# A change to a kernel

A Trainium2 kernel in raw Bass for eight cores. Each change is traced through the code before it is run; then its result is given, and at the end why.

## The inputs

From the reference program:

~~~python
kernel_name = 'mk_conv_seq_d4_conv_nhwc256_r4_e3513c'
~~~

The reference program's inputs, by name, type and shape, before any split over the cores:

~~~text
x: float32 [8, 56, 56, 64]
L0_conv_w_theta: float32 [64, 32]
L0_conv_b_theta: float32 [32]
L0_conv_w_phi: float32 [64, 32]
L0_conv_b_phi: float32 [32]
L0_conv_w_g: float32 [64, 32]
L0_conv_b_g: float32 [32]
L0_conv_w_out: float32 [32, 64]
L0_conv_b_out: float32 [64]
L1_conv_Wq: float32 [64, 64]
L1_conv_Wk: float32 [64, 64]
L1_conv_Wv1: float32 [64, 64]
L1_conv_Wv2: float32 [64, 64]
L1_conv_Wo: float32 [64, 64]
L1_conv_W1: float32 [64, 128]
L1_conv_b1: float32 [128]
L1_conv_W2: float32 [128, 64]
L1_conv_b2: float32 [64]
L1_conv_g_agg: float32 [64]
L1_conv_be_agg: float32 [64]
L1_conv_g_out: float32 [64]
L1_conv_be_out: float32 [64]
L2_conv_wqkv1: float32 [384, 64]
L2_conv_a1: float32 [1, 16]
L2_conv_g1: float32 [64]
L2_conv_b1: float32 [64]
L2_conv_wqkv2: float32 [384, 64]
L2_conv_a2: float32 [1, 16]
L2_conv_g2: float32 [64]
L2_conv_b2: float32 [64]
L2_conv_wqkv3: float32 [384, 64]
L2_conv_a3: float32 [1, 16]
L2_conv_g3: float32 [64]
L2_conv_b3: float32 [64]
L2_conv_wqkv4: float32 [384, 64]
L2_conv_a4: float32 [1, 16]
L2_conv_g4: float32 [64]
L2_conv_b4: float32 [64]
L2_conv_proj_w: float32 [64, 320]
L2_conv_proj_b: float32 [64]
L2_conv_gp: float32 [64]
L2_conv_bp: float32 [64]
L2_conv_edge_skel: int32 [2, 49]
L2_conv_edge_cay: int32 [2, 120]
L3_conv_w1: float32 [2, 8, 8, 8]
L3_conv_b1: float32 [2, 8, 8]
L3_conv_w2: float32 [2, 8, 8, 8]
L3_conv_b2: float32 [2, 8, 8]
~~~

## The kernel

This version passes the check below. Parts that the changes do not touch are left out, as marked.

~~~python
from contextlib import ExitStack
import numpy as np
import concourse.bass as bass
from concourse import mybir
F32 = mybir.dt.float32
BF16 = mybir.dt.bfloat16
ALU = mybir.AluOpType
ACT = mybir.ActivationFunctionType
AX = mybir.AxisListType
CORES = 8
B, H, W, C = 1, 56, 56, 64
N = H * W
P = 128
def on_chip(nc, ctx, signals, stage):
    def buffer(name, shape, dt=F32):
        return ctx.enter_context(nc.sbuf_tensor(f"{stage}_{name}", shape, dt))
    def semaphore(name):
        return signals.enter_context(nc.semaphore(f"{stage}_{name}"))
    return buffer, semaphore, ctx.enter_context(nc.psum_tensor(f"{stage}_banks", [P, 8, 512], F32))
def shifted(ap, offset, dims):
    return bass.AP(ap.tensor, ap.offset + offset, [list(ap.ap[0])] + [list(d) for d in dims])
def wait_for(engine, signal, value):
    if value > 0:
        engine.wait_ge(signal, value)
X_FIRST = 8
X_PARTS = (2, 4)
def load_rows(queue, dst, x, first, rest):
    ROW, NT = 64, H // 2
    pixel = lambda u, t, rows, tiles: bass.AP(x.tensor, x.offset + (2 * t + u) * W * C, [[C, rows], [2 * W * C, tiles], [1, C]])
    for u in range(2):
        queue.dma_start(dst[ROW * u:ROW * u + ROW, 0:X_FIRST, :], pixel(u, 0, ROW, X_FIRST)).then_inc(first, 16)
    queue.dma_start(dst[0:ROW, X_FIRST:NT, :], pixel(0, X_FIRST, ROW, NT - X_FIRST)).then_inc(rest, 16)
# ... lines 33 to 40 stand in the diff
    ROW = 64
    NQ = 8 * W
    QC = N // NQ
    PER = NQ // TT
    KT = [P] * (N // P) + [N % P]
# ... lines 46 to 79 stand in the diff
    def emptied(n):
        e = OWNER[JOBS[n][0]]
        return e, sum(OWNER[what] == e for what, _ in JOBS[:n + 1])
# ... lines 83 to 89 stand in the diff
        projected = [sb("theta", [P, N]), sb("phi", [P, N])]
        less, ones_b = sb("less", [LESS, N], BF16), sb("ones_b", [LESS, P], BF16)
        g = sb("g", [P, NK, A])
        part, nmax, left = sb("part", [TT, PER, QC]), sb("nmax", [TT, PER]), sb("left", [TT, 2, PER])
        nmax_cols = sb("nmax_cols", [TT, PER, 2, D], BF16)
        probs = sb("probs", [P, 4, NQ])
        warm = sb("warm", [P, 512], BF16)
        y = sb("y", [64 + A, 2, PER * 2, ROW])
        rec = sb("rec", [P, NT])
# ... lines 99 to 105 stand in the diff
        score_mm, probs_ready, pv_done = sem("score_mm"), sem("probs_ready"), sem("pv_done")
# ... lines 107 to 115 stand in the diff
            load_later(sp)
        @block.tensor
        def _(pe):
            on_bank = {}
            def free(bank):
                if bank in on_bank:
                    e, count = emptied(on_bank[bank])
                    pe.wait_ge(out_of[e], count)
            def side_job(n):
                what, m = JOBS[n]
                bank = ps[:, BANK[n], :]
                free(BANK[n])
                on_bank[BANK[n]] = n
                if what == "T" and m == 0:
                    pe.wait_ge(ident_in, 16)
                    pe.wait_ge(x_first, 16 * X_PARTS[0])
                if what == "T" and m == X_FIRST // PER:
                    pe.wait_ge(x_rest, 16 * X_PARTS[1])
                if what == "T":
                    for k in range(PER):
                        mm = pe.transpose(bank[0:C, k * P:(k + 1) * P], x_in[:, m * PER + k, :], ident[:, :])
# ... lines 137 to 151 stand in the diff
                    c, kc, t = m
                    pe.wait_ge(act_out, max(emptied(AT["P", (THETA, c)])[1], emptied(AT["P", (PHI, kc)])[1]))
                    r, q = D * GROUP[n], c * NQ + t * TT
                    mm = pe.matmul(bank[0:TT, 0:NQ], projected[THETA][r:r + D, q:q + TT], projected[PHI][r:r + D, kc * NQ:(kc + 1) * NQ], start=True, stop=True)
                if what == "R":
                    pe.wait_ge(nmax_ready, m + 1)
                    if m == 0:
                        pe.wait_ge(cleared, CLEARED)
                        pe.wait_ge(ident_b_made, 1)
                    for t in range(PER):
                        mm = pe.matmul(bank[0:LESS, t * TT:(t + 1) * TT], nmax_cols[:, t, :, :].rearrange("q r d -> q (r d)")[:, 0:LESS], ident_b[0:TT, 0:TT], start=True, stop=True)
                if what == "Y":
                    pe.wait_ge(y_ready, m + 1)
                    for k in range(PER):
                        mm = pe.matmul(bank[:, k * (C + 1):(k + 1) * (C + 1)], y[:, m % 2, 2 * k:2 * k + 2, :].rearrange("p r w -> p (r w)"), wo[:, :], start=True, stop=True)
                mm.then_inc(side_mm, 1)
            def at_of(c, m):
                return ps[0:KT[m], S_BANKS[tile_of(c, m) % 3], 0:NQ]
            def scores(n):
                c, u = n // PAIRS, n % PAIRS
                cols = slice(c * NQ, (c + 1) * NQ)
                if u == 0:
                    pe.wait_ge(act_out, emptied(AT["P", (THETA, c)])[1])
                if n == 0:
                    pe.wait_ge(act_out, emptied(AT["P", (PHI, QC - 1)])[1])
                for m in pair(u):
                    i = tile_of(c, m)
                    if i < 3:
                        free(S_BANKS[i])
                    else:
                        pe.wait_ge(probs_ready, i - 2)
                    r = D * (m % 2)
                    pe.matmul(at_of(c, m), projected[PHI][r:r + D, m * P:m * P + KT[m]], projected[THETA][r:r + D, cols], start=True, stop=False)
            def less_maxima(n):
                c, u = n // PAIRS, n % PAIRS
                if u == 0:
                    pe.wait_ge(act_out, emptied(AT["R", c])[1])
                for m in pair(u):
                    r = D * (m % 2)
                    pe.matmul(at_of(c, m), ones_b[r:r + PIECES, 0:KT[m]], less[r:r + PIECES, c * NQ:(c + 1) * NQ], start=False, stop=True).then_inc(score_mm, 1)
            def values(n):
# ... lines 193 to 199 stand in the diff
                    pe.wait_ge(y_ready, c - 1)
                for m in pair(u):
# ... lines 202 to 214 stand in the diff
                jobs = list(range(at, at + len(beside[n])))
                at += len(jobs)
                if n + 1 < UNITS:
                    scores(n + 1)
                for j in jobs[:2]:
                    side_job(j)
                if n + 1 < UNITS:
                    less_maxima(n + 1)
                if n < UNITS:
                    values(n)
                for j in jobs[2:]:
                    side_job(j)
# ... lines 227 to 242 stand in the diff
                if what in "TPGR":
                    act.wait_ge(side_mm, n + 1)
                if what == "T":
                    act.activation(xT[0:C, m * NQ:(m + 1) * NQ].rearrange("p (r w) -> p r w", w=W),
                                   bank[0:C, :].rearrange("p (r w) -> p r w", w=ROW)[:, :, 0:W], ACT.Copy).then_inc(act_out, 1)
                if what == "P":
                    which, c = m
# ... lines 250 to 260 stand in the diff
            for n in range(UNITS + 1):
                if n < UNITS:
                    c, u = n // PAIRS, n % PAIRS
                    for m in pair(u):
                        i = tile_of(c, m)
                        act.wait_ge(score_mm, i + 1)
                        if i >= 4:
                            act.wait_ge(pv_done, unit_of(i - 4) + 1)
                        act.activation(probs[0:KT[m], i % 4, :], ps[0:KT[m], S_BANKS[i % 3], 0:NQ], ACT.Exp).then_inc(probs_ready, 1)
                if n:
                    for _ in beside[n - 1]:
                        side_job(at)
                        at += 1
            for _ in beside[UNITS]:
                side_job(at)
                at += 1
# ... lines 277 to 291 stand in the diff
                what, m = JOBS[n]
                if what == "A":
                    c, kc, t = m
                    dve.wait_ge(side_mm, n + 1)
                    dve.tensor_reduce(part[:, t, kc:kc + 1], ps[0:TT, BANK[n], 0:NQ], AX.X, ALU.max).then_inc(dve_out, 1)
                    if (kc, t) == (QC - 1, PER - 1):
                        dve.wait_ge(dve_out, emptied(n)[1])
                        maxima(c)
                if what == "Y":
                    tokens_out(m, n)
            def maxima(c):
                STEPS = 5
                dve.tensor_reduce(nmax[:, :], part[:, :, :], AX.X, ALU.max, negate=True).then_inc(nmax_step, 1)
                rest = nmax[:, :]
                for n in range(PIECES):
                    dve.wait_ge(nmax_step, c * STEPS + 2 * n + 1)
                    ins = dve.tensor_copy(nmax_cols[:, :, :, n], rest.unsqueeze(2).broadcast_to([TT, PER, 2]))
                    if n == PIECES - 1:
                        ins.then_inc(nmax_ready, 1)
                        break
                    ins.then_inc(nmax_step, 1)
                    dve.wait_ge(nmax_step, c * STEPS + 2 * n + 2)
                    dve.tensor_tensor(left[:, n, :], rest, nmax_cols[:, :, 0, n], ALU.subtract).then_inc(nmax_step, 1)
                    rest = left[:, n, :]
            def sums_out(c):
                dve.wait_ge(pv_done, (c + 1) * PAIRS)
                for r in (0, 64):
                    ins = dve.tensor_copy(y[r:r + A, c % 2, :, 0:W], ps[r:r + A, 6 + c % 2, 0:NQ].rearrange("p (r w) -> p r w", w=W))
                ins.then_inc(y_ready, 1)
            def tokens_out(c, n):
                pt = ps[:, BANK[n], 0:PER * (C + 1)].rearrange("p (k a) -> p k a", a=C + 1)
                ts = slice(c * PER, (c + 1) * PER)
# ... lines 324 to 326 left out
                dve.tensor_tensor(o[:, ts, :], pt[:, :, 0:C], rec[:, ts].unsqueeze(2).broadcast_to([P, PER, C]), ALU.mult).then_inc(dve_out, 1)
                dve.wait_ge(dve_out, emptied(n)[1])
                dve.tensor_tensor(o[:, ts, :], o[:, ts, :], x_in[:, ts, :], ALU.add).then_inc(out_ready, 1)
            for n in range(len(early)):
                side_job(n)
            at = len(early)
            for n in range(UNITS + 1):
                if n == (QC - 1) * PAIRS + 4:
                    make_later(dve)
                if n and n % PAIRS == 0:
                    sums_out(n // PAIRS - 1)
                for _ in beside[n]:
                    side_job(at)
                    at += 1
        @block.gpsimd
        def _(pool):
            pool.memset(xT[C:C + 1, :], 1.0).then_inc(ones_made, 1)
            pool.wait_ge(ones_made, 1)
            clear_later(pool)
def triangle_stage(nc, signals, tokens, turned_or_nodes, k):
    HEADS, DK = 8, 8
    HH = HEADS // 2
    ROW = 64
    TT = 2 * ROW
# ... lines 351 to 355 left out
    GR = 4
    IIS = H // GR
    UI = 8
    NU = H // UI
# ... lines 360 to 362 left out
    UNITS = 2 * NU
    T_PER = -(-H // 4 // NU)
    PREP_BANKS = (0, 1, 6, 7)
    S_BANKS = (2, 3, 4, 5)
# ... lines 367 to 369 left out
    GT = T2 // 2
# ... lines 371 to 374 left out
    ident, smask, qmask, wk, wq, wv, wo, w1, w2, b1c, rows, ones = (k[n] for n in ("ident", "smask", "qmask", "wk", "wq", "wv", "wo", "w1", "w2", "b1c", "rows", "ones"))
    with ExitStack() as ctx:
        sb, sem, ps = on_chip(nc, ctx, signals, "tri")
        x_t = tokens
        third = turned_or_nodes
        xT = third[0:C, :]
        S = sb("S", [P, HH + 1, JP, W])
# ... lines 382 to 397 left out
        A = [S[:, HH - p, 0:IIS, :].rearrange("p j l -> p (j l)") for p in range(HH)]
# ... lines 399 to 404 left out
        pads_cleared, v1s_cleared, woz_made = sem("pads_cleared"), sem("v1s_cleared"), sem("woz_made")
        prep_mm, prep_act, prep_dve = sem("prep_mm"), sem("prep_act"), sem("prep_dve")
        s_mm, s_act, s_dve = sem("s_mm"), sem("s_act"), sem("s_dve")
        mx_done, sub_done, exp_done = sem("mx_done"), sem("sub_done"), sem("exp_done")
        t_mm, t_out, v1s_done = sem("t_mm"), sem("t_out"), sem("v1s_done")
        dve_unit, pool_unit, dve_used, pool_used = sem("dve_unit"), sem("pool_unit"), sem("dve_used"), sem("pool_used")
        sum_mm, rsum_done, pair_done = sem("sum_mm"), sem("rsum_done"), sem("pair_done")
        wo_mm, wo_out, y_mm, ln = sem("wo_mm"), sem("wo_out"), sem("y_mm"), sem("ln")
        centred, squared, var_ready, log_ready, rstd_ready = (sem(n) for n in ("centred", "squared", "var_ready", "log_ready", "rstd_ready"))
        h_ready, hT_mm, hT_out, hid_mm, hid_out, f_mm, out_ready = (sem(n) for n in (
# ... lines 415 to 418 left out
        PREP = [("T", c) for c in range(NC)] + [(what, c) for c in range(NC) for what in "KQ"] + [("V1", c) for c in range(NC)] + [("V2", c) for c in range(NC)]
# ... lines 420 to 440 left out
        def _(pe):
            def emptied(n):
                e, count = prepared(n)
                pe.wait_ge(prep_by[e], count)
            def prepare(n):
                what, c = PREP[n]
# ... lines 447 to 468 left out
            for j in range(H):
                n = j // 2
                if j % 2 == 0 and n >= len(S_BANKS):
                    e, count = s_emptied(n - len(S_BANKS))
                    pe.wait_ge(s_by[e], count)
# ... lines 474 to 490 left out
            for e in ("act", "dve"):
                pe.wait_ge(s_by[e], S_BY.count(e))
# ... lines 493 to 573 left out
        def keys_queries(engine, e):
            for what, c in PREP:
                if what in "KQ" and PREP_BY[what](c) == e:
# ... lines 577 to 579 left out
                    for m in range(HH if what == "K" else 2):
                        if what == "K":
                            ins = scaled_copy(engine, e, km[:, slot(m), cols], pt, smask[:, m:m + 1])
                        else:
                            ins = scaled_copy(engine, e, qT[:, m, cols], pt, qmask[:, m:m + 1])
                    ins.then_inc(prep_by[e], 1)
        def scores_out(engine, e):
            for n in range(H // 2):
                if S_BY[n] == e:
# ... lines 589 to 591 left out
                    ins = engine.activation(to, src, ACT.Copy) if e == "act" else engine.tensor_copy(to, src)
                    ins.then_inc(s_by[e], 1)
        @block.scalar
        def _(act):
# ... lines 596 to 599 left out
            for c in range(NC):
                act.activation(xT[:, c * CH:(c + 1) * CH].rearrange("p (r w) -> p r w", w=W),
                               taken(("T", c))[0:C, :].rearrange("p (r w) -> p r w", w=ROW)[:, :, 0:W], ACT.Copy).then_inc(prep_act, 1)
            keys_queries(act, "act")
            scores_out(act, "act")
            for c in range(NC):
                act.activation(v1p[:, 8 * c:8 * c + 8, :], taken(("V1", c)).rearrange("p (k c) -> p k c", c=C), ACT.Copy).then_inc(prep_act, 1)
# ... lines 607 to 611 left out
            for c in range(NC):
                pt = taken(("V2", c))
                for d2 in range(2):
                    src = pt[64 * d2:64 * d2 + 64, :].rearrange("p (l h q d) -> p h q l d", l=8, h=HEADS, d=2)
                    for h2_ in range(2):
                        hs = slice(4 * h2_, 4 * h2_ + 4)
                        ins = act.activation(v2s[64 * d2:64 * d2 + 64, hs, :, 8 * c:8 * c + 8].rearrange("p h q l -> p (h q) l"),
                                             src[:, hs, :, :, d2].rearrange("p h q l -> p (h q) l"), ACT.Copy)
                ins.then_inc(prep_act, 1)
            act.wait_ge(v1s_cleared, 1)
            for p in range(HH):
                for tj in range(H // 4):
                    act.wait_ge(t_mm, p * (H // 4) + tj + 1)
                    for s in (1, 0):
                        ins = act.activation(turned(p, s)[:, :, 4 * tj:4 * tj + 4],
                                             ps[:, tj % 2, :].rearrange("p (l s n) -> p s n l", l=4, s=2)[:, s], ACT.Copy)
                    ins.then_inc(t_out, 1)
                for s in (1, 0):
# ... lines 630 to 632 left out
                    for d2 in range(2):
                        r0 = 64 * d2
                        ins = act.activation(shifted(v1s[s][r0:r0 + 64, 0, 0, :], s * DK + d2, [[4 * DK * (s + 1), H], [DK * (s + 1) + 2, 4]]),
                                             shifted(v1p[r0:r0 + 64, 0, :], (s * HH + p) * DK + d2, [[C, H], [2, 4]]), ACT.Copy)
                    ins.then_inc(v1s_done, 1)
                if p + 1 < HH:
                    exponentials(p + 1)
            for n in range(4):
                hf, gp = n // 2, n % 2
                act.wait_ge(wo_mm, n + 1)
                for m in range(2):
                    ins = act.activation(shifted(yT[0:C, :], (2 * gp + m + hf * (IIS // 2) * GR) * ROW, [[GR * ROW, IIS // 2], [1, W]]),
                                         ps[64 * m:64 * m + C, n % 2, 0:HC].rearrange("p (i l) -> p i l", l=W), ACT.Copy)
                ins.then_inc(wo_out, 1)
# ... lines 647 to 659 left out
            for h_ in range(2):
# ... lines 661 to 665 left out
                for c in cs:
                    a, b = FT[c]
                    act.wait_ge(hT_mm, c + 1)
                    act.activation(hT[0:C, a * TT:b * TT], ps[0:C, c % 2, 0:(b - a) * TT], ACT.Copy).then_inc(hT_out, 1)
# ... lines 670 to 681 left out
        def _(pool):
# ... lines 683 to 699 left out
            for g in range(GR):
                pool.tensor_copy(woz[32 * g:32 * g + 32, g, :, :], wo[32 * g:32 * g + 32, :, :]).then_inc(woz_made, 1)
        @block.vector
        def _(dve):
            def maxima(p):
                dve.tensor_reduce(mx[:, p % 2, :], S[:, slot(p), 0:H, :].rearrange("q j l -> q l j"), AX.X, ALU.max).then_inc(mx_done, 1)
            def less_maxima(p):
                dve.wait_ge(mx_done, p + 1)
                dve.tensor_tensor(S[:, slot(p), 0:H, :], S[:, slot(p), 0:H, :], mx[:, p % 2, :].unsqueeze(1).broadcast_to([P, H, W]), ALU.subtract).then_inc(sub_done, 1)
# ... lines 709 to 719 left out
            for e in ("act", "dve"):
                dve.wait_ge(s_by[e], S_BY.count(e))
# ... lines 722 to 744 left out
            def step(ins):
                nonlocal steps
                ins.then_inc(ln, 1)
                steps += 1
            def spread(src, dst, half_):
# ... lines 750 to 755 left out
                dve.tensor_tensor(dst[:, ts, :], src[:, ts, :], stat[:, 1, ts].unsqueeze(2).broadcast_to([P, T2, C]), ALU.add).then_inc(centred, 1)
# ... lines 757 to 802 left out
def triangle_constants(nc, ctx, signals, a, nodes):
    DK, HH, GR = 8, 4, 4
    SCALE = 1.0 / float(DK) ** 0.5
    buffer = lambda name, shape: ctx.enter_context(nc.sbuf_tensor(f"tri_{name}", shape, F32))
    sem = lambda name: signals.enter_context(nc.semaphore(f"tri_{name}"))
# ... lines 808 to 813 left out
    loaded, cleared, made = sem("loaded"), sem("cleared"), sem("made")
    w = lambda name: a["L1_conv_" + name]
    CLEARED = 5
    LOADS = 4 + 6 + 2 * GR + 3 + 2 * 2
    def load(queue):
        n = 0
        queue.wait_ge(cleared, CLEARED)
# ... lines 821 to 834 left out
    def clear(pool):
        for n, (dst, value) in enumerate(((k["mask"][:, :], 0.0), (wide[:, :, :], 0.0), (k["rows"][:, :, :], 0.0), (k["wo"][:, :, :], 0.0), (nodes, 0.0))):
            pool.memset(dst, value).then_inc(cleared, 1)
            pool.wait_ge(cleared, n + 1)
    def make(dve):
        dve.memset(k["ones"][:, :, :], 0.0).then_inc(made, 1)
        dve.wait_ge(made, 1)
# ... lines 842 to 844 left out
        dve.tensor_tensor(k["smask"][:, :], k["mask"][:, 0:HH], k["mask"][:, HH:2 * HH], ALU.add).then_inc(made, 1)
        dve.tensor_reduce(k["qmask"][:, :], k["mask"][:, :].rearrange("p (s h) -> p s h", s=2), AX.X, ALU.add)
        dve.wait_ge(made, 2)
        dve.tensor_scalar(k["smask"][:, :], k["smask"][:, :], SCALE, None, ALU.mult)
    return k, load, clear, make
def graph_stage(nc, signals, nodes, tokens, ident, k_):
    L = 4
    HEADS, DH = 8, 8
    EPS = 1e-5
    STREAMS = 2
# ... lines 855 to 862 left out
    GT = 7
    NG = T2 // GT
    PAIRS = T2 // 2
# ... lines 866 to 887 left out
    LK = STREAMS * L
    with ExitStack() as ctx:
        sb, sem, ps = on_chip(nc, ctx, signals, "gat")
        wqk_, wvp_, wlast, ablk, rows, half, one, gat, scat = (k_[n] for n in ("wqk", "wvp", "wlast", "ablk", "rows", "half", "one", "gather", "scatter"))
        xa = nodes.rearrange("p (k n t c) -> p k n t c", k=STREAMS, n=2, c=C)
        X, acc = xa[:, :, 0], xa[:, :, 1]
        xT = sb("xT", [P, STREAMS, PAIRS, P])
# ... lines 895 to 907 left out
        cleared = sem("cleared")
        spare_rows_zero = sem("spare_rows_zero")
        x_new = sem("x_new")
        xg_mm, xg_out, z_mm, az_done, expz_done, lnz_done, z_done, s_mm = (sem(n) for n in ("xg_mm", "xg_out", "z_mm", "az_done", "expz_done", "lnz_done", "z_done", "s_mm"))
        smax_done, s_sub, s_exp = sem("smax_done"), sem("s_sub"), sem("s_exp")
        turn_mm, proj_mm, xT_out, v2_out, acc_done = (sem(n) for n in ("turn_mm", "proj_mm", "xT_out", "v2_out", "acc_done"))
        st_mm, st_out, sig_mm, sig_done, v2g_mm, msg_done, agg_mm, agg_done = (
            sem(n) for n in ("st_mm", "st_out", "sig_mm", "sig_done", "v2g_mm", "msg_done", "agg_mm", "agg_done"))
        ln, root, sq_done, cent, var_ready, rstd_ready, normed, gained = (
            sem(n) for n in ("ln", "root", "sq_done", "cent", "var_ready", "rstd_ready", "normed", "gained"))
# ... lines 918 to 922 left out
        def _(pe):
# ... lines 924 to 949 left out
            def front(l, k):
# ... lines 951 to 988 left out
                if l == 0 and k == 0:
                    wait(cleared, NCLEAR)
                    pe.matmul(ps[:, 6, :], ident[:, :], msg[:, :, :, :].rearrange("p b t c -> p (b t c)")[:, 0:512], start=True, stop=True).then_inc(spare_rows_zero, 1)
# ... lines 992 to 1056 left out
        def _(act):
            act.wait_ge(cleared, NCLEAR)
            act.preload_act_table_set("natural_log_exp_and_others")
            def nodes_by_channels(l, k):
                for j in range(NT_):
                    act.wait_ge(turn_mm, xt_base(l, k) + j + 1)
                    act.activation(xT[:, k, 4 * j:min(4 * j + 4, PAIRS), :], ps[:, TURN_BANKS[j % len(TURN_BANKS)], 0:P * min(4, PAIRS - 4 * j)].rearrange("p (m n) -> p m n", n=P), ACT.Copy).then_inc(xT_out, 1)
            def scores_by_edge(l, k):
# ... lines 1065 to 1067 left out
                for j, (s_, t0, nt, nq) in enumerate(TURNS[l]):
                    act.wait_ge(st_mm, turned + j + 1)
                    act.activation(shifted(sT[0:E[l], k, 0, 0, :], (4 * s_ * TJ[g] + t0) * 16, [[8, 2 * nt], [TJ[g] * 16, nq], [1, HEADS]]),
                                   ps[0:E[l], 7, 0:2 * nt * P].rearrange("p (m g h) -> p m g h", g=4, h=32)[:, :, 0:nq, 0:HEADS], ACT.Copy).then_inc(st_out, 1)
            def front(l, k):
# ... lines 1073 to 1100 left out
                for j in range(NP_):
                    act.wait_ge(acc_done, (l * STREAMS + k) * NP_ + j + 1)
                    act.activation(v2[:, k, 2 * j:2 * j + 2, :], ps[:, Z_BANKS[j % ZB], 0:384].rearrange("p (m n) -> p m n", n=192)[:, :, 2 * C:3 * C], ACT.Copy).then_inc(v2_out, 1)
# ... lines 1104 to 1128 left out
        def _(pool):
            def row(n):
                return rows[:, n, :].unsqueeze(1).broadcast_to([P, T2, C])
            def layer_norm_end(n, k, gain):
                beside = k and n < LK - 1
# ... lines 1134 to 1146 left out
        def _(dve):
            clear = lambda ap, v=0.0: dve.memset(ap, v).then_inc(cleared, 1)
            clear(sT[:, :, :, :, :])
            clear(msg[:, :, :, :])
            dve.wait_ge(cleared, NCLEAR)
# ... lines 1152 to 1154 left out
            def front(l, k):
# ... lines 1156 to 1166 left out
                def less_maxima(s_):
# ... lines 1168 to 1172 left out
                    dve.tensor_tensor(se[:, k, s_, 0:CW[l]].rearrange("p (m e) -> p m e", e=E[l]), pt,
                                      smax[:, k, s_, 0:m].unsqueeze(2).broadcast_to([P, m, E[l]]), ALU.subtract).then_inc(s_sub, 1)
# ... lines 1175 to 1216 left out
            def step(ins):
                nonlocal steps
                ins.then_inc(ln, 1)
# ... lines 1220 to 1238 left out
            def back(l, k):
# ... lines 1240 to 1253 left out
                def sums_out(gr):
                    dve.wait_ge(agg_mm, lk * 2 * NG + 2 * gr + 2)
                    r = rs[:, GT * HEADS * gr:GT * HEADS * (gr + 1)].unsqueeze(2).broadcast_to([P, GT * HEADS, DH])
                    ins = dve.tensor_tensor(y[:, GT * gr:GT * gr + GT, :].rearrange("p t (h d) -> p (t h) d", d=DH),
                                            ps[:, 4 + gr % 2, 0:GT * C].rearrange("p (n d) -> p n d", d=DH), r, ALU.mult)
                    ins.then_inc(agg_done, 1)
# ... lines 1260 to 1286 left out
            for k in range(STREAMS):
# ... lines 1288 to 1294 left out
                dve.tensor_tensor(y[:, :, :], acc[:, k, :, :], rows[:, 2 * L, :].unsqueeze(1).broadcast_to([P, T2, C]), ALU.add).then_inc(ln, 1)
# ... lines 1296 to 1302 left out
def graph_constants(nc, ctx, signals, a):
    L, BETA, J = 4, 0.8, W + 7
# ... lines 1305 to 1307 left out
    buffer = lambda name, shape, dt=F32: ctx.enter_context(nc.sbuf_tensor(f"gat_{name}", shape, dt))
    sem = lambda name: signals.enter_context(nc.semaphore(f"gat_{name}"))
# ... lines 1310 to 1312 left out
    loaded, cleared, chained = sem("loaded"), sem("loads_cleared"), sem("chained")
    CLEARED, LOADS = 10, 2 * L + 3 + 4 + 5 + 2 + 4
    def later(ctx):
        buffer = lambda name, shape, dt=F32: ctx.enter_context(nc.sbuf_tensor(f"gat_{name}", shape, dt))
# ... lines 1317 to 1320 left out
        def load(queue):
            queue.wait_ge(cleared, CLEARED)
# ... lines 1323 to 1335 left out
        def clear(pool):
            flat = [(k["wvp"][:, :, :, :], 0.0), (k["wlast"][:, :, :], 0.0), (ecol_i[:, :], 0), (k["half"][:, :], -0.5), (k["one"][:, :], 1.0), (k["scatter"][:, :, :], 0.0)]
            flat += [(k["gather"][g][d][:, :], 0.0) for g in range(2) for d in range(2)]
            for n, (dst, value) in enumerate(flat):
                pool.memset(dst, value).then_inc(cleared, 1)
                pool.wait_ge(cleared, n + 1)
        def make(dve):
            dve.wait_ge(loaded, 16 * LOADS)
            dve.wait_ge(cleared, CLEARED)
            steps = 0
            def step(ins):
                nonlocal steps
                ins.then_inc(chained, 1)
# ... lines 1349 to 1369 left out
def fourier_constants(nc, ctx, signals, a):
    D = 2 * C
    buffer = lambda name, shape: ctx.enter_context(nc.sbuf_tensor(f"fft_{name}", shape, F32))
    sem = lambda name: signals.enter_context(nc.semaphore(f"fft_{name}"))
    k = {"tab": buffer("tab", [P, sum(n for _, n in DFT_PARTS)]), "w": [buffer("w1", [P, D]), buffer("w2", [P, D])], "b": [buffer("b1", [P, 1]), buffer("b2", [P, 1])]}
    loaded, cleared = sem("loaded"), sem("rows_cleared")
    LOADS = 5
    def later(tokens):
# ... lines 1378 to 1381 left out
        def clear(pool):
            pool.memset(tokens[:, H // 2:, :], 0.0).then_inc(cleared, 1)
            pool.wait_ge(cleared, 1)
# ... lines 1385 to 1390 left out
def fourier_stage(nc, signals, x, ident, k, out):
    LAMBDA = 0.01
    T, ROW = 32, 64
# ... lines 1394 to 1398 left out
    GT = 7
# ... lines 1400 to 1412 left out
    with ExitStack() as ctx:
        sb, sem, ps = on_chip(nc, ctx, signals, "fft")
        Z = sb("Z", [P, C, KW])
        S = sb("S", [P, KW, KH])
# ... lines 1417 to 1422 left out
        cleared, mm_done, stored = sem("cleared"), sem("mm_done"), sem("stored")
        out_by = {e: sem(f"{e}_out") for e in ("act", "dve")}
        clipped, shrunk = sem("clipped"), sem("shrunk")
# ... lines 1426 to 1428 left out
        def _(sp):
# ... lines 1430 to 1437 left out
        def _(pe):
            def bank(name, j):
# ... lines 1440 to 1448 left out
            for j in range(4):
                at = bank("along_w", j)
                for m in range(16):
                    for u in range(2):
                        rows = slice(ROW * u, ROW * u + W)
# ... lines 1454 to 1463 left out
            for name, before, src, w in (("dense1", "along_h", S[:, :, :].rearrange("p a b -> p (a b)"), wd[0]), ("dense2", "dense1", S1[:, :], wd[1])):
                done(before)
                for j in range(2):
                    cols = slice(HALF[0] * j, HALF[0] * j + HALF[j])
                    pe.matmul(bank(name, j)[:, 0:HALF[j]], w[:, :], src[:, cols], start=True, stop=True).then_inc(mm_done, 1)
            pe.wait_ge(shrunk, 2)
            for j in range(4):
                at = bank("turn", j)
                for kw in range(8 * j, min(8 * j + 8, KW)):
                    for lo in (LO, HI):
                        mm = pe.matmul(at[lo:lo + KH, (kw - 8 * j) * C:(kw - 8 * j + 1) * C], S2[lo:lo + C, kw, :], ident[lo:lo + C, lo:lo + C], start=True, stop=True)
                mm.then_inc(mm_done, 1)
            done("turn")
            pe.wait_ge(cleared, 2)
            for j in range(8):
                at = bank("back_h", j)
# ... lines 1480 to 1484 left out
            for j in range(LAST):
                at = bank("back_w", j)
# ... lines 1487 to 1490 left out
        def copies(engine, e, copy):
            for name, j in [(name, j) for name, count in STAGE for j in range(count)]:
# ... lines 1493 to 1499 left out
                if name == "along_w":
                    copy(Z[lo:lo + 2 * T, 16 * j:16 * j + 16, :], at[lo:lo + 2 * T, 0:16 * KW].rearrange("p (c n) -> p c n", n=KW))
                if name == "along_h":
                    copy(S[:, KWS[0] * j:KWS[0] * j + KWS[j], :], at[:, 0:KWS[j] * KH].rearrange("p (a b) -> p a b", b=KH))
                if name == "turn":
                    m = min(8, KW - 8 * j)
                    if j == 0:
                        engine.wait_ge(cleared, 2)
# ... lines 1508 to 1525 left out
        def _(act):
            copies(act, "act", lambda to, src: act.activation(to, src, ACT.Copy).then_inc(out_by["act"], 1))
        @block.vector
        def _(dve):
            copies(dve, "dve", lambda to, src: dve.tensor_copy(to, src).then_inc(out_by["dve"], 1))
        @block.gpsimd
        def _(pool):
            pool.memset(turned[:, :, :], 0.0).then_inc(cleared, 1)
            pool.wait_ge(cleared, 1)
            pool.memset(V[:, :, :], 0.0).then_inc(cleared, 1)
def dft_tables():
    kw, kh = np.arange(KW), np.arange(H - KH, H)
    h_in = np.concatenate([np.arange(u, H, 2) for u in range(2)])
    def wave(rows, cols):
        turn = 2.0 * np.pi * (np.outer(rows, cols) % W) / W
        s = np.sin(turn)
        return np.cos(turn) / np.sqrt(W), np.where(np.abs(s) < 1e-12, 0.0, s) / np.sqrt(W)
    def by_32(m):
        padded = np.zeros((64, m.shape[1]))
        padded[0:H // 2], padded[32:32 + H // 2] = m[0:H // 2], m[H // 2:]
        return padded
    c1, s1 = wave(np.arange(W), kw)
    c2, s2 = wave(h_in, kh)
    both = np.where((kw == 0) | (kw == W // 2), 1.0, 2.0)[:, None]
    upper = {"w_real": c1, "w_imag": -s1, "h_real": by_32(c2), "h_imag": by_32(-s2), "back_h_real": c2.T, "back_h_imag": s2.T, "back_w": both * c1.T}
    lower = {"w_real": c1, "w_imag": -s1, "h_real": by_32(s2), "h_imag": by_32(c2), "back_h_real": -s2.T, "back_h_imag": c2.T, "back_w": -both * s1.T}
    table = np.zeros((P, sum(n for _, n in DFT_PARTS)), np.float32)
    at = 0
    for name, n in DFT_PARTS:
        for first, parts in ((0, upper), (64, lower)):
            m = parts[name]
            table[first:first + m.shape[0], at:at + m.shape[1]] = m
        at += n
    return table
def conv_sequence(nc, a, out):
    with ExitStack() as signals, ExitStack() as ctx:
        buffer = lambda name, shape: ctx.enter_context(nc.sbuf_tensor(name, shape, F32))
        ident = buffer("ident", [P, P])
        tokens = buffer("tokens", [P, 32, C])
        nodes = buffer("nodes", [P, 2 * C * H // 2])
        tri, *tri_later = triangle_constants(nc, ctx, signals, a, nodes[:, :])
        gat, gat_later = graph_constants(nc, ctx, signals, a)
        fft, fft_later = fourier_constants(nc, ctx, signals, a)
        rows = tokens[:, 0:H // 2, :]
        def later(ctx):
            loads, clears, makes = zip(tri_later, gat_later(ctx), fft_later(tokens))
            def each(fs):
                def all_of(engine):
                    for f in fs:
# ... lines 1575 to 1587 stand in the diff
        w = a.pop(f"L2_conv_wqkv{l + 1}").reshape(8, 48, C)
        q, k, v1, v2 = (w[:, s].reshape(-1, C) for s in (slice(0, 16), slice(16, 32), slice(32, 40), slice(40, 48)))
        wqk.append(np.concatenate([q.T, k.T], 0))
        wvp.append(np.concatenate([v1.T, proj[:, C * l:C * (l + 1)].T, v2.T], 1))
        acols.append(np.tile(a.pop(f"L2_conv_a{l + 1}")[0], 8))
    wvp.append(np.concatenate([proj[:, 4 * C:].T, np.zeros((C, 2 * C), np.float32)], 1))
    a["graph_wqk"], a["graph_wvp"], a["graph_a"] = np.stack(wqk), np.stack(wvp), np.stack(acols, 1)
    for n in (1, 2):
        w = a.pop(f"L3_conv_w{n}")
        m = np.zeros((2, 8, 8, 2, 8, 8), np.float32)
        for k in range(8):
            for r in range(2):
                for s in range(2):
                    m[r, k, :, s, k, :] = w[(r + s) % 2, k]
        a[f"fourier_w{n}"], a[f"fourier_b{n}"] = m.reshape(2 * C, 2 * C), a.pop(f"L3_conv_b{n}").reshape(2 * C, 1)
    a["dft"] = dft_tables()
    a["identity"] = np.eye(P, dtype=np.float32)
    a["row_of"] = (np.arange(P) % 64).astype(np.float32)[:, None]
    a["iota_row"] = np.tile(np.arange(64, dtype=np.float32), (P, 1))
    a["head_mask"] = np.kron(np.eye(8, dtype=np.float32), np.ones((8, 1), np.float32))
    a["head_mask16"] = np.kron(np.eye(8, 32, dtype=np.float32), np.ones((16, 1), np.float32))
    return a
def kernel(**inputs):
    import concourse.bacc as _bacc
    from concourse.bass_utils import run_bass_kernel_spmd as _run
    nc = _bacc.Bacc("TRN2", target_bir_lowering=False, num_devices=1)
    x = np.ascontiguousarray(inputs["x"])
    arrays, args = {}, {}
    for name, v in laid_out(inputs).items():
        v = np.ascontiguousarray(v[0:1] if name == "x" else v)
        arrays[f"in_{name}_dram"] = v
        args[name] = nc.dram_tensor(f"in_{name}_dram", v.shape, mybir.dt.from_np(v.dtype), kind="ExternalInput").ap()
# ... lines 1620 to 1622 left out
    return np.concatenate([r.results[core]["out_0_dram"] for core in range(CORES)], axis=0)
~~~

## The check

Each version is built for the chip and then run in the instruction-level simulator with its race detector on. The run must end, and the outputs must be finite and agree with the reference within bounds. A version can fail by a data race, a semaphore race, a deadlock, NaN or inf, wrong values, a read of memory that it has not written, or a refusal by the build. The simulator fills memory that was never written with NaN and refuses most reads of bytes that still belong to an earlier tile.

## Change 1, to the kernel above

~~~diff
--- before.py
+++ after.py
@@ -33,8 +33,8 @@
     queue.dma_start(dst[ROW:2 * ROW, X_FIRST:NT - 1, :], pixel(1, X_FIRST, ROW, NT - 1 - X_FIRST)).then_inc(rest, 16)
     queue.dma_start(dst[ROW:ROW + W, NT - 1:NT, :], pixel(1, NT - 1, W, 1)).then_inc(rest, 16)
     queue.dma_start(dst[ROW + W:2 * ROW, NT - 1:NT, :], pixel(0, 0, ROW - W, 1)).then_inc(rest, 16)
-def nonlocal_stage(nc, signals, x, w_theta, b_theta, w_phi, b_phi, w_g, b_g, w_out, b_out, identity, ident, tokens, later):
-    D = w_theta.shape[1]
+def nonlocal_stage(nc, signals, x, w_both, w_g, w_out, identity, ident, tokens, later):
+    D = w_both.shape[2]
     A = D + 1
     TT = 2 * W
     NT = N // TT
@@ -46,34 +46,35 @@
     NK = len(KT)
     PAIRS = (NK + 1) // 2
     UNITS = QC * PAIRS
-    G = 15
+    G_PARTS = [range(0, 7), range(7, 14), range(14, 20), range(20, NK)]
     PIECES = 3
     LESS = D + PIECES
     pair = lambda u: range(2 * u, min(2 * u + 2, NK))
     THETA, PHI = 0, 1
+    AHEAD = 3
     early = [("T", 0), ("T", 1), ("P", (THETA, 0)), ("P", (PHI, 0))]
     for c in range(1, QC):
         early += [("T", c + 1)] * (c + 1 < QC) + [("P", (PHI, c))] + [("A", (0, c - 1, t)) for t in range(PER)]
-    early += [("A", (0, QC - 1, t)) for t in range(PER)] + [("P", (THETA, 1)), ("G", 0), ("G", 1), ("R", 0)]
+        early += [("G", c // 2 - 1)] * (c % 2 == 0) + [("P", (THETA, 1))] * (c == 3)
+    early += [("A", (0, QC - 1, t)) for t in range(PER)] + [("A", (1, kc, t)) for kc in range(AHEAD) for t in range(PER)] + [("G", 3), ("R", 0)]
     beside = [[] for _ in range(UNITS + 1)]
     for c in range(QC):
         first = c * PAIRS
         if c + 1 < QC:
-            beside[first + PAIRS - 2].append(("R", c + 1))
+            beside[first + PAIRS - 3].append(("R", c + 1))
         if c + 2 < QC:
             beside[first + PAIRS // 2].append(("P", (THETA, c + 2)))
         beside[min(first + PAIRS + 2, UNITS)].append(("Y", c))
-    ahead, PAIRS_AHEAD = [("A", (c, kc, t)) for c in range(1, QC) for kc in range(QC) for t in range(PER)], QC * PER // 2
-    given = 0
+    ahead = [("A", (c, kc, t)) for c in range(1, QC) for kc in range(QC) for t in range(PER)][AHEAD * PER:]
     for n in range(UNITS):
-        upto = min(2 * (-(-PAIRS_AHEAD * (n + 4) // PAIRS)), given + 4, len(ahead))
-        beside[n] = ahead[given:upto] + beside[n]
-        given = max(given, upto)
+        beside[n] = ahead[2 * n:2 * n + 2] + beside[n]
+    assert 2 * UNITS >= len(ahead)
     JOBS = early + [job for jobs in beside for job in jobs]
     AT = {job: n for n, job in enumerate(JOBS)}
     OWNER = {"T": "act", "P": "act", "G": "act", "A": "dve", "R": "act", "Y": "dve"}
     S_BANKS, SIDE_BANKS = (0, 1, 2), (3, 4, 5)
-    BANK = [n % 8 if n < len(early) else SIDE_BANKS[(n - len(early)) % 3] for n in range(len(JOBS))]
+    R_BANK = 5
+    BANK = [R_BANK if n == len(early) - 1 else n % 8 if n < len(early) else SIDE_BANKS[(n - len(early)) % 3] for n in range(len(JOBS))]
     GROUP = [m[2] % 4 if n < len(early) else 2 + m[2] % 2 if what == "A" else None for n, (what, m) in enumerate(JOBS) for m in [m if what == "A" else (0, 0, 0)]]
     tile_of = lambda c, m: c * NK + m
     unit_of = lambda i: i // NK * PAIRS + i % NK // 2
@@ -83,7 +84,7 @@
     with ExitStack() as ctx:
         sb, sem, ps = on_chip(nc, ctx, signals, "nl")
         ident_b = sb("ident_b", [P, P], BF16)
-        w4 = [sb("w_theta4", [C + 1, 4, D]), sb("w_phi4", [C + 1, 4, D])]
+        w8 = sb("w_both", [C + 1, 8, D])
         wg, wo = sb("wg", [C + 1, A]), sb("wo", [64 + A, C + 1])
         x_in = sb("x_in", [P, NT, C])
         xT = sb("xT", [C + 1, N])
@@ -99,7 +100,7 @@
         o = tokens
         load_later, clear_later, make_later = later(ctx)
         ident_in, w_in, wg_in, wo_in = sem("ident_in"), sem("w_in"), sem("wg_in"), sem("wo_in")
-        cleared, ones_made, made, ident_b_made, warm_ready = sem("cleared"), sem("ones_made"), sem("made"), sem("ident_b_made"), sem("warm_ready")
+        cleared, ones_made, ident_b_made, warm_ready = sem("cleared"), sem("ones_made"), sem("ident_b_made"), sem("warm_ready")
         x_first, x_rest = sem("x_first"), sem("x_rest")
         side_mm, act_out, dve_out = sem("side_mm"), sem("act_out"), sem("dve_out")
         nmax_step, nmax_ready = sem("nmax_step"), sem("nmax_ready")
@@ -107,9 +108,8 @@
         y_ready, rec_ready, out_ready = sem("y_ready"), sem("rec_ready"), sem("out_ready")
         out_of = {"act": act_out, "dve": dve_out}
         block = ctx.enter_context(nc.Block())
-        CLEARED = 5
-        MADE = 3
-        WARMING = 10
+        CLEARED = 3
+        WARMING, WARM_AT_P, WARM_AT_R = 10, 3, 6
         @block.sync
         def _(sp):
             load_rows(sp, x_in, x, x_first, x_rest)
@@ -137,15 +137,14 @@
                 if what == "P":
                     which, c = m
                     if m == (THETA, 0):
-                        pe.wait_ge(w_in, 16 * 4)
+                        pe.wait_ge(w_in, 16)
                         pe.wait_ge(ones_made, 1)
                     pe.wait_ge(act_out, emptied(AT["T", c])[1])
-                    mm = pe.matmul(bank[:, 0:NQ], w4[which][:, :, :].rearrange("p i d -> p (i d)"), xT[:, c * NQ:(c + 1) * NQ], start=True, stop=True)
+                    mm = pe.matmul(bank[:, 0:NQ], w8[:, 4 * which:4 * which + 4, :].rearrange("p i d -> p (i d)"), xT[:, c * NQ:(c + 1) * NQ], start=True, stop=True)
                 if what == "G":
-                    tiles = range(G) if m == 0 else range(G, NK)
-                    pe.wait_ge(wg_in, 16 * 2)
-                    pe.wait_ge(made, MADE)
-                    pe.wait_ge(act_out, emptied(AT["T", QC - 1])[1])
+                    tiles = G_PARTS[m]
+                    pe.wait_ge(wg_in, 16)
+                    pe.wait_ge(act_out, emptied(AT["T", min(2 * m + 1, QC - 1)])[1])
                     for t in tiles:
                         mm = pe.matmul(bank[0:KT[t], (t - tiles[0]) * A:(t - tiles[0] + 1) * A], xT[:, t * P:t * P + KT[t]], wg[:, :], start=True, stop=True)
                 if what == "A":
@@ -193,7 +192,7 @@
                 c, u = n // PAIRS, n % PAIRS
                 pe.wait_ge(probs_ready, tile_of(c, pair(u)[-1]) + 1)
                 if n == 0:
-                    pe.wait_ge(act_out, emptied(AT["G", 1])[1])
+                    pe.wait_ge(act_out, emptied(AT["G", len(G_PARTS) - 1])[1])
                 if u == 0 and c < 2:
                     free(6 + c)
                 if u == 0 and c >= 2:
@@ -202,13 +201,21 @@
                     r = 64 * (m % 2)
                     mm = pe.matmul(ps[r:r + A, 6 + c % 2, 0:NQ], g[0:KT[m], m, :], probs[0:KT[m], tile_of(c, m) % 4, :], start=(m < 2), stop=(m >= NK - 2))
                 mm.then_inc(pv_done, 1)
+            def warming(count):
+                for n in range(count):
+                    pe.matmul(ps[:, 7, :], warm[:, 0:P], warm[:, :], start=True, stop=True)
             pe.wait_ge(warm_ready, 1)
-            for n in range(WARMING):
-                pe.matmul(ps[:, 7, :], warm[:, 0:P], warm[:, :], start=True, stop=True)
-            for n in range(len(early)):
+            warming(WARMING)
+            for n in range(2):
                 side_job(n)
-            pe.wait_ge(wo_in, 64)
+            warming(WARM_AT_P)
+            for n in range(2, len(early) - 1):
+                side_job(n)
             scores(0)
+            free(7)
+            warming(WARM_AT_R)
+            side_job(len(early) - 1)
+            pe.wait_ge(wo_in, 16)
             less_maxima(0)
             at = len(early)
             for n in range(UNITS + 1):
@@ -227,16 +234,10 @@
         @block.scalar
         def _(act):
             act.dma_start(ident[:, :], identity).then_inc(ident_in, 16)
-            for t, w, v in ((w4[THETA], w_theta, b_theta), (w4[PHI], w_phi, b_phi)):
-                act.dma_start(t[0:C, :, :], w.unsqueeze(1).broadcast_to([C, 4, D])).then_inc(w_in, 16)
-                act.dma_start(t[C:C + 1, :, :], v.unsqueeze(0).unsqueeze(0).broadcast_to([1, 4, D])).then_inc(w_in, 16)
-            act.wait_ge(cleared, 2)
-            act.dma_start(wg[0:C, 0:D], w_g).then_inc(wg_in, 16)
-            act.dma_start(wg[C:C + 1, 0:D], b_g.unsqueeze(0)).then_inc(wg_in, 16)
-            for r in (0, 64):
-                act.dma_start(wo[r:r + D, 0:C], w_out).then_inc(wo_in, 16)
-                act.dma_start(wo[r + D:r + A, 0:C], b_out.unsqueeze(0)).then_inc(wo_in, 16)
             act.preload_act_table_set("natural_log_exp_and_others")
+            act.dma_start(w8[:, :, :], w_both).then_inc(w_in, 16)
+            act.dma_start(wg[:, :], w_g).then_inc(wg_in, 16)
+            act.dma_start(wo[:, :], w_out).then_inc(wo_in, 16)
             def side_job(n):
                 what, m = JOBS[n]
                 bank = ps[:, BANK[n], :]
@@ -250,11 +251,12 @@
                     act.activation(projected[which][:, c * NQ:(c + 1) * NQ], bank[:, 0:NQ], ACT.Copy).then_inc(act_out, 1)
                 if what == "R":
                     act.activation(less[:, m * NQ:(m + 1) * NQ], bank[0:LESS, 0:NQ], ACT.Copy).then_inc(act_out, 1)
-                if what == "G" and m == 0:
-                    act.activation(g[:, 0:G, :], bank[:, 0:G * A].rearrange("p (m a) -> p m a", a=A), ACT.Copy).then_inc(act_out, 1)
-                if what == "G" and m == 1:
-                    act.activation(g[:, G:NK - 1, :], bank[:, 0:(NK - 1 - G) * A].rearrange("p (m a) -> p m a", a=A), ACT.Copy)
-                    act.activation(g[0:KT[-1], NK - 1, :], bank[0:KT[-1], (NK - 1 - G) * A:(NK - G) * A], ACT.Copy).then_inc(act_out, 1)
+                if what == "G":
+                    full = [t for t in G_PARTS[m] if KT[t] == P]
+                    ins = act.activation(g[:, full[0]:full[-1] + 1, :], bank[:, 0:len(full) * A].rearrange("p (m a) -> p m a", a=A), ACT.Copy)
+                    if G_PARTS[m][-1] == NK - 1:
+                        ins = act.activation(g[0:KT[-1], NK - 1, :], bank[0:KT[-1], len(full) * A:(len(full) + 1) * A], ACT.Copy)
+                    ins.then_inc(act_out, 1)
             for n in range(len(early)):
                 side_job(n)
             at = len(early)
@@ -277,15 +279,10 @@
         @block.vector
         def _(dve):
             dve.memset(warm[:, :], 0.0).then_inc(warm_ready, 1)
-            dve.memset(wg[:, :], 0.0).then_inc(cleared, 1)
-            dve.memset(wo[:, :], 0.0).then_inc(cleared, 1)
             dve.memset(ones_b[:, :], 1.0).then_inc(cleared, 1)
             dve.memset(nmax_cols[:, :, :, :], 0.0).then_inc(cleared, 1)
             dve.memset(y[:, :, :, :], 1.0).then_inc(cleared, 1)
             dve.wait_ge(cleared, CLEARED)
-            dve.memset(wg[C:C + 1, D:A], 1.0).then_inc(made, 1)
-            dve.memset(wo[D:A, C:C + 1], 1.0).then_inc(made, 1)
-            dve.memset(wo[64 + D:64 + A, C:C + 1], 1.0).then_inc(made, 1)
             dve.wait_ge(ident_in, 16)
             dve.tensor_copy(ident_b[:, :], ident[:, :]).then_inc(ident_b_made, 1)
             def side_job(n):
@@ -1575,13 +1572,22 @@
                         f(engine)
                 return all_of
             return each(loads), each(clears), each(makes)
-        nonlocal_stage(nc, signals, a["x"], *[a["L0_conv_" + k] for k in ("w_theta", "b_theta", "w_phi", "b_phi", "w_g", "b_g", "w_out", "b_out")],
-                       a["identity"], ident, rows, later)
+        nonlocal_stage(nc, signals, a["x"], a["nonlocal_w_both"], a["nonlocal_w_g"], a["nonlocal_w_out"], a["identity"], ident, rows, later)
         triangle_stage(nc, signals, rows, nodes[:, :], {**tri, "ident": ident})
         graph_stage(nc, signals, nodes[:, :], rows, ident, gat)
         fourier_stage(nc, signals, tokens, ident, fft, out)
 def laid_out(inputs):
     a = {k: np.ascontiguousarray(v) for k, v in inputs.items()}
+    w = {k: a.pop("L0_conv_" + k) for k in ("w_theta", "b_theta", "w_phi", "b_phi", "w_g", "b_g", "w_out", "b_out")}
+    with_bias = lambda k: np.concatenate([w["w_" + k], w["b_" + k][None]], 0)
+    a["nonlocal_w_both"] = np.stack([with_bias(k) for k in ("theta", "phi") for _ in range(4)], 1)
+    a["nonlocal_w_g"] = np.pad(with_bias("g"), ((0, 0), (0, 1)))
+    a["nonlocal_w_g"][-1, -1] = 1.0
+    wo = np.pad(with_bias("out"), ((0, 0), (0, 1)))
+    wo[-1, -1] = 1.0
+    a["nonlocal_w_out"] = np.zeros((64 + len(wo), C + 1), np.float32)
+    for r in (0, 64):
+        a["nonlocal_w_out"][r:r + len(wo)] = wo
     proj = a.pop("L2_conv_proj_w")
     wqk, wvp, acols = [], [], []
     for l in range(4):
~~~

### Trace

1. Hunks in diff order.
- Signature: six weight arguments become `w_both`, `w_g`, `w_out`; `D = w_both.shape[2]`.
- Schedule: `G` becomes four `G_PARTS`. P(THETA,1) and 12 "A" jobs of chunk 1 go into `early`. `ahead` now gives exactly two jobs per unit. "R" moves to `first + PAIRS - 3`. `R_BANK = 5`.
- Buffers and semaphores: `w8` replaces `w4`; `made` is gone; `CLEARED = 3`; warm counts are added.
- PE: waits of 16 on `w_in`, `wg_in`, `wo_in`; new "G" waits; extra `warming` on bank 7; R0 issued after `scores(0)`.
- ACT: three weight DMAs, and generic "G" copies.
- DVE: memsets of `wg` and `wo` are removed.
- Host: weights are packed in `laid_out`.

2. Sizes. W=56, so TT=112, NQ=448, N=3136, QC=7, PER=4. KT is 24 tiles of 128 and one of 64, so NK=25, PAIRS=13, UNITS=91. Theta is stacked 4 times and phi 4 times with C+1=65 rows, so `w_both` is [65, 8, D], matching `w8`. `projected` has 128 rows read at `D * GROUP` up to group 3, which fits D=32, A=33, LESS=35.

3. Weights. Are all bytes of `wg` and `wo` written without the memsets? `np.pad` adds column 33 with the corner set to 1.0, so `w_g` is [65,33]. `w_out` is zeros [97,65] in float32, filled at rows 0..32 and 64..96. Each full buffer is covered by one DMA with one increment of 16, and PE waits for 16 before the first use of each. The DMAs no longer follow any memset, so dropping `act.wait_ge(cleared, 2)` loses nothing. DVE has three `cleared` increments left: `ones_b`, `nmax_cols`, `y`. That equals CLEARED.

4. Early list by index: T0=0, T1=1, P(TH,0)=2, P(PH,0)=3; c=1 gives 4..9; c=2 gives 10..16 with G0=16; c=3 gives 17..23 with P(TH,1)=23; c=4 gives 24..30 with G1=30; c=5 gives 31..36; c=6 gives 37..42 with G2=42; A(0,6) is 43..46; A(1,0..2) is 47..58; G3=59; R0=60. Length 61.

5. Does each G part wait for enough of `xT`? G0 ends at column 896 = 2*448 and waits for T1. G1 ends at 1792 = 4*448 and waits for T3. G2 ends at 2560, below 2688, and waits for T5. G3 ends at 3136 and waits for T6. The widest output is 7*33=231 columns, within a bank. The ACT copies cover tiles 0..6, 7..13, 14..19, 20..23, and tile 24 on 64 rows. Tile 20..23's copy has no increment but precedes tile 24's on ACT, whose queue is strict FIFO by the Trainium skill's PSUM page; `values(0)` waits for job 59's count.

6. Does the added warming collide on bank 7? The first 13 matmuls precede job 7, the first user of bank 7, and jobs 0 and 1 use banks 0 and 1. The later six follow `free(7)`, where `on_bank[7]` is job 55, an "A" emptied by DVE. `values` first writes bank 7 in unit 13, from PE itself, and DVE reads it only after `pv_done`. No collision.

7. R0 in bank 5: `free(5)` waits for job 53, then records 60. Job 61 takes bank 3 (held by 59), job 62 bank 4 (held by 52), job 63 bank 5 (held by 60). `scores(0)` takes banks 0 and 1, freed from jobs 56 and 57. `side_mm` still rises in JOBS order. PE issues 47..59 without needing R0, and DVE reaches `maxima(0)` at job 46, so R0's wait for `nmax_ready` 1 is met.

8. Does A(1,kc,t) in `early` overwrite `part` while `maxima(0)` reads it? The reduce increments `nmax_step`, and `dve.wait_ge(nmax_step, c * STEPS + 2 * n + 1)` comes before DVE goes on. Ordered.

9. Spread of `ahead`. It is 6*28=168 less 12, so 156 jobs; the assertion 182 >= 156 holds, but it only tests the total. Chunk c (2 to 6) occupies indices 28(c-1)-12 to 28c-13; chunk 1 has 0..15. Two jobs per unit means the last job of chunk c, A(c,6,3), is in unit (28c-13)//2.
- c=1: index 15, unit 7.
- c=2: index 43, unit 21.
- c=3: index 71, unit 35.
- c=4: index 99, unit 49.
- c=5: index 127, unit 63.
- c=6: index 155, unit 77.

10. Where is R(c)? In unit 13(c-1)+10: R1=10, R2=23, R3=36, R4=49, R5=62, R6=75. Does each come after its last "A"? R1, R2 and R3 do. R4 shares unit 49, but `ahead[...] + beside[n]` puts A, A before R, and PE runs `jobs[:2]` first, so it holds. R5 in unit 62 comes before A(5,6,3) in unit 63.

11. Check the R5 case against the engines. `beside[62]` is `ahead[124:126]`, namely A(5,6,0) and A(5,6,1), then R5. `beside[63]` starts with A(5,6,2), A(5,6,3). No other list holds those jobs. PE at unit 62 reaches `pe.wait_ge(nmax_ready, m + 1)` with m=5, so it needs 6. `nmax_ready` rises once per `maxima`, which is called only if `(kc, t) == (QC - 1, PER - 1)`. Chunks 0..4 give 5. The sixth increment needs DVE to run A(5,6,3), which first waits for `side_mm`, n+1; that matmul stands after the wait in the same PE program. PE waits for DVE and DVE for PE. MATMULs are in program order, and the wait blocks the stream.

12. Is theta ready for the shifted "A" jobs? P(THETA,c+2) is in unit 13c+6, and A(c+2) starts in unit 14c+8: 6 before 8, and 58 before 64. That part holds. R6 at unit 75 has the same defect against unit 77.

13. Ranking. The weights, warming, banks and G pieces close. The certain fault on every schedule is R5: with 28 "A" jobs per chunk against 26 given per 13 units, A(5,6,3) in unit 63 comes after R5 in unit 62. The forecast is that the run stops in unit 62 with PE waiting for `nmax_ready` 6.

Verdict before the run: it deadlocks (chance of passing: 2 in 100).

### Result

The version deadlocked.

~~~text
DeadlockException: Deadlock detected!
simulate(): machine quiescent with 30 timeline(s) still parked — deadlock:
  core 0 I-1384: parked on SemWait { wait: SyncWait { sync_type: semaphore, id: 122, ant_name: Some("nl_nmax_ready"), wait_mode: sem_ge_imm, wait_value: Some(6), wait_reg: None }, receive_overhead_ns: 29 }
  core 0 I-2179: parked on SemWait { wait: SyncWait { sync_type: semaphore, id: 118, ant_name: Some("nl_side_mm"), wait_mode: sem_ge_imm, wait_value: Some(201), wait_reg: None }, receive_overhead_ns: 8 }
  core 0 I-2773: parked on SemWait { wait: SyncWait { sync_type: semaphore, id: 118, ant_name: Some("nl_side_mm"), wait_mode: sem_ge_imm, wait_value: Some(202), wait_reg: None }, receive_overhead_ns: 7 }
[cut]
~~~

## Trying a fix

Step 11 found this fault. I-1384 is PE's R5 wait for `nl_nmax_ready` 6; I-2179 is ACT awaiting R5 itself, job 200, at `nl_side_mm` 201; I-2773 is DVE awaiting A(5,6,2), job 201, at 202. Step 12's R6 needs the same mend: 28 "A" jobs per 13 units.

~~~diff
--- before.py
+++ after.py
@@ -68,8 +68,9 @@
     ahead = [("A", (c, kc, t)) for c in range(1, QC) for kc in range(QC) for t in range(PER)][AHEAD * PER:]
     for n in range(UNITS):
-        beside[n] = ahead[2 * n:2 * n + 2] + beside[n]
+        beside[n] = ahead[2 * (n + n // PAIRS):2 * (n + 1 + (n + 1) // PAIRS)] + beside[n]
     assert 2 * UNITS >= len(ahead)
     JOBS = early + [job for jobs in beside for job in jobs]
     AT = {job: n for n, job in enumerate(JOBS)}
+    assert all(AT["R", c] > AT["A", (c, QC - 1, PER - 1)] for c in range(QC))
     OWNER = {"T": "act", "P": "act", "G": "act", "A": "dve", "R": "act", "Y": "dve"}
     S_BANKS, SIDE_BANKS = (0, 1, 2), (3, 4, 5)
~~~

By R(c)'s unit, 28c-6 "A" jobs are given against 28c-12 needed, so R5 and R6 follow their maxima. A(c+2) still starts in unit 13c+8, after theta in 13c+6. The last unit of a chunk takes four jobs; its fourth reuses a bank that DVE empties before the next `sums_out`. All 156 are given by unit 72. A hidden fault after unit 62 is the remaining risk. Chance of passing: 90 in 100.

The patched version passed the check.

The run confirms that the order of R(c) after its "A" jobs lets the program end with right values; it was not run on a chip. The patch cures the fault and gives up only the even two jobs per unit. The added assertion ran when the kernel was built and held for all seven chunks; it checks exactly that order.

"28c-6" fails for c=6: all 156 are given. A(c+2) does start in unit 13c+8 in the patched version, but "still" is right only for c=0: the failing version had 14c+8. "The last unit of a chunk takes four jobs" holds for the first five chunks only: units 77 and 90 get no "A" job, since all are given by unit 72.

## Why change 1 failed

The rule comes from the code: an in-order program must not wait for a result whose input it issues later, so every "A" job of a chunk must stand before that chunk's R in `JOBS`. Before the change, `PAIRS_AHEAD` protected these lines by pacing the jobs at 28 per 13 units. A chip would hang too (not run).

The trace in hindsight. Steps 9 to 11 decided it, and the counts in the message fit their indices.

Step 1 has false statements. It says "six weight arguments", but the old signature has eight, from `w_theta` to `b_out`. It says that P(THETA,1) goes into `early`, but that job was already there and only moves forward. Nothing later rests on either. It also says "`ahead` now gives exactly two jobs per unit". The 156 jobs end with unit 77, and units 78 to 90 get none. Step 9 has the right range, so nothing rests on it.

Step 5 closed the unsignalled first "G" copy by the FIFO queue: the increment on tile 24's copy, a later ACT copy, covers it. The patched version passing the simulator does not settle that for a chip.

Step 12's second fault, R6 in unit 75 against unit 77, is real but was never reached. The patched version lacks it: A(6,6,3) stands in unit 72, and A(5,6,3) in unit 59 ahead of R5 in unit 62.

To carry over. When a static interleave of jobs is re-paced, compare jobs supplied with jobs consumed per period and check the last period: each job's producers must stand earlier in the in-order PE list. A larger lead or a faster pace must also be checked against the projections that the jobs read, from the first period on.
